# A change to a kernel

A Trainium2 kernel in raw Bass for eight cores. Each change is traced through the code before it is run; then its result is given, and at the end why.

## The inputs

From the reference program:

~~~python
kernel_name = 'mk_seq_preln_d1_jaxref_1024_8fc87c'
def setup_inputs(seed: int = 0):
    np.random.seed(seed)
    _w = jnp.asarray
    def _L0_attn_setup():
        import jax, jax.numpy as jnp
        import numpy as np
        import math
        N_HEADS, D_HEAD, D_MODEL = (16, 64, 1024)
        B, S = (4, 2048)
        NEG_MASK = -100000.0
        key = jax.random.key(seed)
        ks = jax.random.split(key, 9)
        bound = math.sqrt(6.0 / (D_MODEL + D_HEAD))
        def w(k):
            return jax.random.uniform(k, (N_HEADS, D_MODEL, D_HEAD), jnp.float32, -bound, bound)
        return {'x': jax.random.normal(ks[0], (B, S, D_MODEL), jnp.float32), 'Q_w': w(ks[1]), 'Q_b': jnp.zeros((N_HEADS, D_HEAD), jnp.float32), 'K_w': w(ks[2]), 'K_b': jnp.zeros((N_HEADS, D_HEAD), jnp.float32), 'V_w': w(ks[3]), 'V_b': jnp.zeros((N_HEADS, D_HEAD), jnp.float32), 'O_w': jax.random.uniform(ks[4], (N_HEADS, D_HEAD, D_MODEL), jnp.float32, -bound, bound), 'O_b': jnp.zeros((D_MODEL,), jnp.float32)}
    _L0_attn_in = _L0_attn_setup()
    def _L0_ffn_setup():
        import jax, jax.numpy as jnp
        import numpy as np
        B, S, D_MODEL, D_HIDDEN = (4, 2048, 1024, 4096)
        def act_quant(x):
            scale = 127.0 / jnp.clip(jnp.max(jnp.abs(x), axis=-1, keepdims=True), 1e-05)
            return jnp.clip(jnp.round(x * scale), -128, 127) / scale
        def weight_quant(w):
            scale = 1.0 / jnp.clip(jnp.mean(jnp.abs(w)), 1e-05)
            return jnp.clip(jnp.round(w * scale), -1, 1) / scale
        def bit_linear(x, w):
            xq = x + jax.lax.stop_gradient(act_quant(x) - x)
            wq = w + jax.lax.stop_gradient(weight_quant(w) - w)
            return jnp.einsum('bsd,hd->bsh', xq, wq)
        def depthwise_conv1d(x_bcl, w, b):
            y = jax.lax.conv_general_dilated(x_bcl, w, window_strides=(1,), padding=[(1, 1)], dimension_numbers=('NCH', 'OIH', 'NCH'), feature_group_count=x_bcl.shape[1])
            return y + b[None, :, None]
        key = jax.random.key(seed)
        ks = jax.random.split(key, 5)
        lim1 = 1.0 / np.sqrt(D_MODEL)
        lim2 = 1.0 / np.sqrt(D_HIDDEN)
        limc = 1.0 / np.sqrt(3.0)
        return {'x': jax.random.normal(ks[0], (B, S, D_MODEL), dtype=jnp.float32), 'w1': jax.random.uniform(ks[1], (D_HIDDEN, D_MODEL), jnp.float32, -lim1, lim1), 'conv_w': jax.random.uniform(ks[2], (D_HIDDEN, 1, 3), jnp.float32, -limc, limc), 'conv_b': jax.random.uniform(ks[3], (D_HIDDEN,), jnp.float32, -limc, limc), 'w2': jax.random.uniform(ks[4], (D_MODEL, D_HIDDEN), jnp.float32, -lim2, lim2)}
    _L0_ffn_in = _L0_ffn_setup()
    _d = {
        "L0_attn_x": _L0_attn_in["x"],
        "L0_attn_Q_w": _L0_attn_in["Q_w"],
        "L0_attn_Q_b": _L0_attn_in["Q_b"],
        "L0_attn_K_w": _L0_attn_in["K_w"],
        "L0_attn_K_b": _L0_attn_in["K_b"],
        "L0_attn_V_w": _L0_attn_in["V_w"],
        "L0_attn_V_b": _L0_attn_in["V_b"],
        "L0_attn_O_w": _L0_attn_in["O_w"],
        "L0_attn_O_b": _L0_attn_in["O_b"],
        "L0_ffn_w1": _L0_ffn_in["w1"],
        "L0_ffn_conv_w": _L0_ffn_in["conv_w"],
        "L0_ffn_conv_b": _L0_ffn_in["conv_b"],
        "L0_ffn_w2": _L0_ffn_in["w2"],
    }
    _x0 = _d["L0_attn_x"]
    _d["L0_attn_x"] = jax.random.normal(jax.random.fold_in(jax.random.key(seed), 1), (16, 2048, 1024), dtype=_x0.dtype)
    del _x0
    return _d
~~~

## The kernel

This version passes the check below. Parts that the changes do not touch are left out, as marked.

~~~python
import contextlib
import numpy as np
import concourse.bass as bass
import concourse.mybir as mybir
from concourse.bass_utils import run_bass_kernel_spmd
F32 = mybir.dt.float32
BF16 = mybir.dt.bfloat16
F8 = mybir.dt.float8e4
AF = mybir.ActivationFunctionType
ALU = mybir.AluOpType
AX = mybir.AxisListType
MAGIC = float(np.float32(3 * 2.0 ** 22))
D = 1024
# ... lines 14 to 16 left out
EPS = 1e-5
def build_program(nseq, S):
    NP = S // 512
    NT = S // 128
    nc = bass.Bass("TRN2", target_bir_lowering=False)
    def din(name, shape, dt=F32):
        return nc.dram_tensor(name, shape, dt, kind="ExternalInput").ap()
    t_x = din("x", [nseq, S, D])
    t_wq4 = din("wq4", [4, 128, 8192])
    t_qb = din("qbias", [128, 8])
    t_kb = din("kbias", [128, 8])
# ... lines 28 to 34 stand in the diff
    t_tri = din("trimask", [128, 128], BF16)
# ... lines 36 to 41 stand in the diff
        return es.enter_context(nc.semaphore(name))
    def sb(name, shape, dt):
        return es.enter_context(nc.sbuf_tensor(name, shape, dt))
    ident_bf = sb("c_idb", [128, 128], BF16)
    ident_f32 = sb("c_idf", [128, 128], F32)
    trimask = sb("c_tri", [128, 128], BF16)
    ones8s = sb("c_o8", [128, 64], BF16)
    ones128 = sb("c_on", [128, 128], F32)
    pasum = sb("c_pa", [128, 66], F32)
    qb_t = sb("c_qb", [128, 8], F32)
# ... lines 52 to 58 stand in the diff
    sw2_bc = sb("c_s2", [128, 1], F32)
    mw2_bc = sb("c_m2", [128, 1], F32)
    magic_bc = sb("c_mg", [128, 1], F32)
    mhalf = sb("c_mh", [128, 2], F32)
    nmagic_bc = sb("c_nmg", [128, 1], F32)
    const_in = sem("const_in")
    const_cast = sem("const_cast")
    with nc.Block() as blk:
        @blk.sync
        def _(sync):
            sync.dma_start(out=ident_bf[:, :], in_=t_idb[:, :]).then_inc(const_in, 16)
            sync.dma_start(out=ident_f32[:, :], in_=t_idf[:, :]).then_inc(const_in, 16)
            sync.dma_start(out=trimask[:, :], in_=t_tri[:, :]).then_inc(const_in, 16)
# ... lines 72 to 80 stand in the diff
            gpsimd.dma_start(out=ob_b[:, :], in_=t_ob.broadcast_to([128, D])).then_inc(const_cast, 16)
            gpsimd.wait_ge(const_cast, 32)
        @blk.vector
        def _(vector):
            vector.memset(ones128[:, :], 1.0)
# ... lines 86 to 94 stand in the diff
    a_var = sem("a_var")
    a_pow = sem("a_pow")
    a_norm = sem("a_norm")
    u_mm = sem("u_mm")
    u_ev = sem("u_ev")
    b_sq = sem("b_sq")
# ... lines 101 to 109 left out
    w_absload = [sem("w_absload0"), sem("w_absload1")]
    w_abs = sem("w_abs")
    g_sum = sem("g_sum")
    g_scale = sem("g_scale")
    q_load = [sem("q_load0"), sem("q_load1")]
    q_mul = sem("q_mul")
    q_clip = sem("q_clip")
    q_done = sem("q_done")
    q_store = [sem("q_store0"), sem("q_store1")]
# ... lines 119 to 126 stand in the diff
        if s == 0 and c == 2:
            us.append(("ws", 0))
# ... lines 129 to 135 left out
    class Schedule:
        def __init__(self, s):
# ... lines 138 to 158 left out
            for p in range(NP):
                n = 32 * (p + 1)
                if p < NP - 1:
# ... lines 162 to 167 stand in the diff
                for j in range(n):
# ... lines 169 to 191 left out
            for p in range(NP - 2):
                n = 32 * (p + 1)
                lo = max(self.end[("tp", 4 * p + 7)], step_no[(p, 0, 0)] + 1) + 1
# ... lines 195 to 216 stand in the diff
        c0 = s * NP
        with contextlib.ExitStack() as st:
            def alloc(name, shape, dt):
                return st.enter_context(nc.sbuf_tensor(f"{name}{s}", shape, dt))
            Q_sb = alloc("a_Q", [128, 8 * S], BF16)
# ... lines 222 to 233 stand in the diff
            zrec = alloc("b_zr", [128, 8], F32)
# ... lines 235 to 243 stand in the diff
            AVps = st.enter_context(nc.psum_tensor(f"b_av{s}", [128, 1024], F32))
            Fps = [st.enter_context(nc.psum_tensor(f"b_f{k}_{s}", [128, 512], F32)) for k in range(2)]
# ... lines 246 to 254 left out
            def mmn(u):
                return m_base[s] + sc.mm_no[u] + 1
# ... lines 257 to 259 left out
            def _(sync):
# ... lines 261 to 279 left out
                if s == 0:
                    for k in range(8):
# ... lines 282 to 298 stand in the diff
                    for k in range(4):
# ... lines 300 to 304 left out
                for r in range(2 * NP):
                    if s == 0 and r == 2:
                        for k in range(2):
# ... lines 308 to 320 stand in the diff
                            gpsimd.wait_ge(g_scale, i // 32 + 1)
                        gpsimd.wait_ge(q_load[i % 2], 16 * (i // 2 + 1))
                        gpsimd.tensor_scalar(qi, qi, sw[:, 0:1], MAGIC,
                                             ALU.mult, ALU.add).then_inc(q_mul, 1)
# ... lines 325 to 334 left out
            def _(tensor):
                def unit(u, a, b):
# ... lines 337 to 341 left out
                    for k in range(a, b):
# ... lines 343 to 352 left out
                                tensor.wait_ge(u_ev, ev(("tp", 4 * u[1] + 3)))
# ... lines 354 to 382 left out
                        elif kind == "o":
                            if k == 0:
                                tensor.wait_ge(u_ev, ev(("at", u[1] // 4, 7)))
                                tensor.wait_ge(a_oload, 16 * (s + 1))
# ... lines 387 to 392 stand in the diff
                                               start=True, stop=True)
                    if b == SIZE[kind] and kind not in ("qb", "kb"):
                        mm.then_inc(u_mm, 1)
# ... lines 396 to 446 left out
            def _(scalar):
# ... lines 448 to 465 left out
                def root(c):
                    scalar.wait_ge(b_prod, c0 + c + 1)
                    scalar.activation(smf[0:8, 4:5], smf[0:8, 3:4], AF.Sqrt).then_inc(b_sqrt, 1)
                def loads_at(slot):
# ... lines 470 to 477 left out
                    for n in sc.sums[slot]:
                        if n < 32:
# ... lines 480 to 492 stand in the diff
                    if hp == 0 and kc == 0:
                        scalar.wait_ge(u_ev, ev(("cb", p)))
# ... lines 495 to 508 left out
            def _(vector):
                def n_stats(c, b, i):
                    u, h = 4 * c + 2 * b + i // 2, i % 2
                    if h == 0:
                        vector.wait_ge(a_xload[u % 2], ld(u, False))
                    vector.bn_stats(bns[:, (b * 4 + i) * 6:(b * 4 + i + 1) * 6],
                                    xt[:, (u % 2) * D + h * 512:(u % 2) * D + (h + 1) * 512]).then_inc(a_stat, 1)
# ... lines 516 to 536 left out
                def n_norm(u):
                    b, i = (u % 4) // 2, u % 2
                    if u >= 2:
                        vector.wait_ge(u_mm, mmn(("tp", u - 2)))
                    vector.tensor_scalar(xh[:, i * D:(i + 1) * D], xt[:, i * D:(i + 1) * D],
                                         mv[:, b * 4 + 2 * i:b * 4 + 2 * i + 1],
                                         nst[:, b * 8 + 6 + i:b * 8 + 7 + i],
                                         ALU.subtract, ALU.mult).then_inc(a_norm, 1)
# ... lines 545 to 565 left out
                def evacuate(u):
# ... lines 567 to 620 left out
                    elif kind == "o":
                        h = u[2]
                        x0 = (u[1] % 2) * D + h * 512
                        vector.wait_ge(b_xob, s * NT + u[1] + 1)
                        if s == 0 and u[1] == 0 and h == 0:
# ... lines 626 to 637 stand in the diff
                            ti = 0 if u[0] == "qb" else 1
# ... lines 639 to 672 left out
                for i in range(NSTEP):
# ... lines 674 to 676 left out
# ... lines 677 to 682 stand in the diff
                            vector.reduce_sum(pasum[:, n:n + 1], wst[:, (n % 2) * D:(n % 2 + 1) * D],
# ... lines 684 to 724 stand in the diff
        if t + 2 < T:
            m_order += [("tp", 2 * t + 4), ("tp", 2 * t + 5), ("g", t + 2)]
    m_no = {e: n for n, e in enumerate(m_order)}
    MN = len(m_order)
    def w2_at(k):
        m = k - 32 - LAG
# ... lines 731 to 737 stand in the diff
        r0 = s * MN
        with contextlib.ExitStack() as st:
            def alloc(name, shape, dt):
                return st.enter_context(nc.sbuf_tensor(f"{name}{s}", shape, dt))
            hps = [st.enter_context(nc.psum_tensor(f"c_hp{k}_{s}", [128, 512], F32)) for k in range(3)]
# ... lines 743 to 750 stand in the diff
# ... lines 751 to 769 left out
            def mr(e):
# ... lines 771 to 779 stand in the diff
                                   ).then_inc(f_w2load[c], 16)
                for i in range(4 * T):
                    t, b = divmod(i, 4)
                    sync.wait_ge(f_fin, s * 4 * T + i + 1)
# ... lines 784 to 786 left out
                for b in range(4):
                    sync.wait_ge(f_out[b], 16 * T * (s + 1))
            @blk.gpsimd
            def _(gpsimd):
# ... lines 791 to 805 stand in the diff
            def _(tensor):
                def shared(e):
                    if r0 + m_no[e] > 0:
                        tensor.wait_ge(m_read, r0 + m_no[e])
                def norm_tp(u):
                    tensor.wait_ge(d_round, u0 + u + 1)
                    shared(("tp", u))
                    for c in range(8):
                        tp = tensor.transpose(mpb16[:, c * 128:(c + 1) * 128],
                                              cxm[:, (u % 2) * D + c * 128:(u % 2) * D + (c + 1) * 128],
                                              ident_bf[:, :])
                    tp.then_inc(d_tp, 1)
                def norm_g(j):
                    tensor.wait_ge(d_gdiag, j0 + j + 1)
                    shared(("g", j))
                    tensor.matmul(mps[:, 0:256], ones128[:, :], gdg[:, :],
# ... lines 822 to 833 stand in the diff
                                           xq[t % 4][:, fc * 258:(fc + 1) * 258],
                                           start=(fc == 0), stop=(fc == 7))
                    mm.then_inc(f_w1mm, 1)
# ... lines 837 to 844 stand in the diff
                                           Hr[:, (k % 4) * 258 + jj:(k % 4) * 258 + jj + 256],
                                           start=(jj == 0), stop=(jj == 2))
                    mm.then_inc(f_conv, 1)
# ... lines 848 to 862 left out
                def chain_a(t):
# ... lines 864 to 868 left out
                    tp.then_inc(f_ctp, 1)
                def chain_b(t):
                    tensor.wait_ge(f_s2, j0 + t + 1)
# ... lines 872 to 881 stand in the diff
# ... lines 882 to 899 left out
            def _(scalar):
                def silu(k):
                    scalar.wait_ge(f_conv, k0 + k + 1)
                    if k >= HB:
                        scalar.wait_ge(f_hmul, (k0 + k - HB) // 2 + 1)
                    sl = (k % HB) * 256
# ... lines 906 to 927 stand in the diff
# ... lines 928 to 934 left out
            def _(vector):
                def n_stats(j, i):
                    u, h = 2 * j + i // 2, i % 2
                    vector.bn_stats(bns[:, i * 6:(i + 1) * 6],
                                    x2[:, u * D + h * 512:u * D + (h + 1) * 512]).then_inc(d_stat, 1)
                def n_rstd(j):
                    vector.wait_ge(d_stat, 4 * (j0 + j + 1))
                    for i in range(2):
                        vector.bn_aggr(mv[:, 2 * i:2 * i + 2], bns[:, i * 12:(i + 1) * 12])
                    vector.drain()
                    vector.tensor_scalar_add(
                        nst.rearrange("p (a b) -> p a b", a=1)[:, :, 0:2],
                        mv.rearrange("p (i two) -> p two i", two=2)[:, 1:2, :], EPS
                    ).then_inc(d_var, 1)
                def n_newton(j):
                    vector.wait_ge(d_pow, j0 + j + 1)
                    vector.tensor_mul(nst[:, 4:6], nst[:, 2:4], nst[:, 2:4])
                    vector.drain()
                    vector.tensor_mul(nst[:, 4:6], nst[:, 4:6], nst[:, 0:2])
                    vector.drain()
                    vector.tensor_scalar(nst[:, 4:6], nst[:, 4:6], -0.5, 1.5, ALU.mult, ALU.add)
                    vector.drain()
                    vector.tensor_mul(nst[:, 6:8], nst[:, 2:4], nst[:, 4:6])
                    vector.drain()
                def n_norm(j, i):
                    u = 2 * j + i
                    if u >= 2:
                        vector.wait_ge(d_round, u0 + u - 1)
                    vector.tensor_scalar(cxt[:, i * D:(i + 1) * D], x2[:, u * D:(u + 1) * D],
                                         mv[:, 2 * i:2 * i + 1], nst[:, 6 + i:7 + i],
                                         ALU.subtract, ALU.mult).then_inc(d_norm, 1)
                def n_amax(j, i):
                    vector.wait_ge(d_norm, u0 + 2 * j + i + 1)
                    vector.reduce_max(nst[:, 8 + i:9 + i], cxt[:, i * D:(i + 1) * D],
                                      axis=AX.X, apply_absolute_value=True)
                def n_scale(j):
# ... lines 971 to 976 left out
                    vector.drain()
# ... lines 978 to 992 stand in the diff
                    if i == 0 and j > 0:
                        vector.tensor_copy(col(j - 1, 257, 258), src[:, :, 0:1])
                    if i == 1 and j + 1 < T:
# ... lines 996 to 1019 stand in the diff
                                      G1[t % 4][:, :]).then_inc(f_h, 1)
# ... lines 1021 to 1074 left out
                def final(t, b):
                    v, h = divmod(b, 2)
                    u = 2 * t + v
                    if j0 + t > 0:
                        vector.wait_ge(f_out[b], 16 * (j0 + t))
                    vector.wait_ge(f_w2mm, k0 + (t + 1) * 32)
                    vector.scalar_tensor_tensor(
                        obuf[:, b * 512:(b + 1) * 512], ops[:, b * 512:(b + 1) * 512],
# ... lines 1083 to 1101 stand in the diff
                    if fin_t >= 0:
# ... lines 1103 to 1122 left out
                    if j < T:
# ... lines 1124 to 1140 left out
                        if hc == 27 and j == T - 1:
# ... lines 1142 to 1150 stand in the diff
_CACHE = {}
# ... lines 1152 to 1156 left out
def kernel(L0_attn_x, L0_attn_Q_w, L0_attn_Q_b, L0_attn_K_w, L0_attn_K_b,
# ... lines 1158 to 1161 left out
    B, S, _ = x.shape
# ... lines 1163 to 1169 left out
    asf = lambda a: np.ascontiguousarray(np.asarray(a, dtype=np.float32))
    q4 = [asf(w).transpose(1, 0, 2).reshape(8, 128, 8, 128).transpose(1, 2, 0, 3).reshape(128, 8 * D)
          for w in (L0_attn_Q_w, L0_attn_K_w)]
    q4.append(asf(L0_attn_V_w).transpose(1, 0, 2).reshape(8, 128, 2, 512).transpose(1, 2, 0, 3).reshape(128, 8 * D))
# ... lines 1174 to 1179 stand in the diff
        "qbias": np.ascontiguousarray(asf(L0_attn_Q_b).reshape(8, 128).T),
# ... lines 1181 to 1187 stand in the diff
        "trimask": tri,
# ... lines 1189 to 1199 left out
~~~

## The check

Each version is built for the chip and then run in the instruction-level simulator with its race detector on. The run must end, and the outputs must be finite and agree with the reference within bounds. A version can fail by a data race, a semaphore race, a deadlock, NaN or inf, wrong values, a read of memory that it has not written, or a refusal by the build. The simulator fills memory that was never written with NaN and refuses most reads of bytes that still belong to an earlier tile.

## Change 1, to the kernel above

~~~diff
--- before.py
+++ after.py
@@ -28,7 +28,7 @@
     t_vb = din("vbias", [1, D])
     t_ob = din("obias", [1, D])
     t_w12 = din("w12", [64, 128, D])
-    t_cw = din("cw", [128, 96])
+    t_cdg = din("cdiag", [128, 96 * 128])
     t_cb = din("cb", [128, 32])
     t_idb = din("ident_bf", [128, 128], BF16)
     t_idf = din("ident_f32", [128, 128])
@@ -36,6 +36,7 @@
     t_o8 = din("ones8s", [128, 64], BF16)
     t_out = nc.dram_tensor("out", [nseq, S, D], F32, kind="ExternalOutput").ap()
     t_wb = nc.dram_tensor("wb_s", [4, 128, 8192], BF16, kind="Internal").ap()
+    t_dgb = nc.dram_tensor("dgb_s", [128, 96 * 128], BF16, kind="Internal").ap()
     t_w12q = nc.dram_tensor("w12q_s", [8, 128, 8, D], F8, kind="Internal").ap()
     es = contextlib.ExitStack()
     def sem(name):
@@ -52,7 +53,6 @@
     kb_t = sb("c_kb", [128, 8], F32)
     vb_b = sb("c_vb", [128, D], BF16)
     ob_b = sb("c_ob", [128, D], BF16)
-    cw_t = sb("c_cw", [128, 96], F32)
     cb_t = sb("c_cb", [128, 32], F32)
     sw1_bc = sb("c_s1", [128, 1], F32)
     mw1_bc = sb("c_m1", [128, 1], F32)
@@ -72,9 +72,8 @@
             sync.dma_start(out=ones8s[:, :], in_=t_o8[:, :]).then_inc(const_in, 16)
             sync.dma_start(out=qb_t[:, :], in_=t_qb[:, :]).then_inc(const_in, 16)
             sync.dma_start(out=kb_t[:, :], in_=t_kb[:, :]).then_inc(const_in, 16)
-            sync.dma_start(out=cw_t[:, :], in_=t_cw[:, :]).then_inc(const_in, 16)
             sync.dma_start(out=cb_t[:, :], in_=t_cb[:, :]).then_inc(const_in, 16)
-            sync.wait_ge(const_in, 128)
+            sync.wait_ge(const_in, 112)
         @blk.gpsimd
         def _(gpsimd):
             gpsimd.dma_start(out=vb_b[:, :], in_=t_vb.broadcast_to([128, D])).then_inc(const_cast, 16)
@@ -86,9 +85,39 @@
             vector.memset(magic_bc[:, :], MAGIC)
             vector.memset(mhalf[:, :], -0.5)
             vector.memset(nmagic_bc[:, :], -MAGIC)
+    d_stat = sem("d_stat")
+    d_var = sem("d_var")
+    d_pow = sem("d_pow")
+    d_norm = sem("d_norm")
+    d_scale = sem("d_scale")
+    d_magic = sem("d_magic")
+    d_round = sem("d_round")
+    d_tp = sem("d_tp")
+    d_gdiag = sem("d_gdiag")
+    d_gbc = sem("d_gbc")
+    m_read = sem("m_read")
+    f_w1load = [sem(f"f_w1load{k}") for k in range(8)]
+    f_w2load = [sem(f"f_w2load{k}") for k in range(2)]
+    f_dgload = [sem(f"f_dgload{k}") for k in range(8)]
+    f_w1mm = sem("f_w1mm")
+    f_h = sem("f_h")
+    f_conv = sem("f_conv")
+    f_silu = sem("f_silu")
+    f_mx = sem("f_mx")
+    f_max = sem("f_max")
+    f_ctp = sem("f_ctp")
+    f_s2 = sem("f_s2")
+    f_s2bc = sem("f_s2bc")
+    f_hmul = sem("f_hmul")
+    f_hq = sem("f_hq")
+    f_w2mm = sem("f_w2mm")
+    f_fin = sem("f_fin")
+    f_out = [sem(f"f_out{k}") for k in range(4)]
+    T = S // 256
     a_wload_of = [[sem(f"a_wload{r}_{k}") for k in range(8)] for r in range(nseq)]
     a_wstore = sem("a_wstore")
     a_ocast = sem("a_ocast")
+    a_dcast = sem("a_dcast")
     a_oload = sem("a_oload")
     a_xload = [sem("a_xload0"), sem("a_xload1")]
     a_stat = sem("a_stat")
@@ -119,8 +148,8 @@
     steps = [(p, hp, kc) for p in range(NP) for hp in range(8) for kc in range(4 * (p + 1))]
     step_no = {e: i for i, e in enumerate(steps)}
     NSTEP = len(steps)
-    SIZE = {"tp": 8, "q": 8, "k": 8, "v": 8, "qb": 8, "kb": 8, "cb": 1, "at": 4, "o": 8, "ws": 1}
-    COST = {"tp": 0.3, "at": 0.3, "cb": 0.5, "ws": 0.5}
+    SIZE = {"tp": 8, "q": 8, "k": 8, "v": 8, "qb": 8, "kb": 8, "cb": 1, "at": 4, "o": 8, "ws": 1, "nt": 8, "ng": 1}
+    COST = {"tp": 0.3, "at": 0.3, "cb": 0.5, "ws": 0.5, "nt": 0.3, "ng": 2.0}
     def chunk_units(c, s):
         us = [("tp", 4 * c + j) for j in range(4)]
         us += [("q", c, oc) for oc in range(8)] + [("k", c, oc) for oc in range(8)]
@@ -162,6 +191,8 @@
                     queue = chunk_units(p + 1, s)
                 else:
                     queue = [("o", u, h) for u in range(4 * p) for h in range(2)]
+                    for j in range(2):
+                        queue[16 + 6 * j:16 + 6 * j] = [("nt", 2 * j), ("nt", 2 * j + 1), ("ng", j)]
                 total = sum(SIZE[u[0]] * COST.get(u[0], 1.0) for u in queue) + 8 * 4 * 0.3
                 rate = (total - 16) / (n - 4 if p < NP - 1 else n)
                 credit = 0.0
@@ -195,22 +226,29 @@
                 hi = step_no[(p, 0, 0)] + n * 7 // 10
                 for k in range(14):
                     self.norm[lo + (hi - lo) * k // 13].append((p + 2, k))
+            self.norm2 = [[] for _ in range(NSTEP + 2)]
+            for j in range(2):
+                lo = self.end[("o", 2 * j + 1, 1)] + 1
+                if j == 1:
+                    lo = max(lo, self.first[("nt", 0)] - 6)
+                hi = self.first[("nt", 2 * j)]
+                for k in range(11):
+                    self.norm2[lo + (hi - lo) * k // 11].append((j, k))
             self.sums = [[] for _ in range(NSTEP + 2)]
             if s == 0:
                 s1, s2 = step_no[(1, 0, 0)] + 1, step_no[(2, 0, 0)] + 1
-                self.sums[0] += [0, 1, 2, 3]
                 for k in range(16):
-                    self.sums[1 + 2 * k].append(4 + k)
-                for k in range(12):
-                    self.sums[s1 + 2 * k].append(20 + k)
-                for k in range(8):
-                    self.sums[s1 + 34 + 3 * k].append(32 + k)
-                for k in range(24):
-                    self.sums[s2 + 3 * k].append(40 + k)
+                    self.sums[1 + 2 * k].append(k)
+                    self.sums[s1 + 15 * k // 8].append(16 + k)
+                for k in range(6):
+                    self.sums[s1 + 44 + 3 * k].append(32 + k)
+                for k in range(26):
+                    self.sums[s2 + 3 * k].append(38 + k)
+                assert self.end[("ws", 0)] < s1 + 50 and self.end[("ws", 1)] > s2 + 75
     sched = [Schedule(s) for s in range(nseq)]
     u_base = [sum(len(sched[r].no) for r in range(s)) for s in range(nseq)]
     m_base = [sum(len(sched[r].mm_no) for r in range(s)) for s in range(nseq)]
-    def stage_attn(s, x2):
+    def stage_attn(s, x2, xqr, G1r):
         sc = sched[s]
         e0 = s * NSTEP
         g0 = s * NP * 8
@@ -222,12 +260,9 @@
             K_sb = alloc("a_K", [128, 8 * S], BF16)
             V_sb = alloc("a_V", [128, NT * NH * 65], BF16)
             VOW = alloc("a_vo", [128, 8192], BF16)
-            xhat = alloc("a_xh", [128, 4096], BF16)
             xt = alloc("a_xt", [128, 2 * D], F32)
-            xh = alloc("a_xm", [128, 2 * D], BF16)
             ptil = alloc("b_pt", [128, 4 * 1024], BF16)
             atok = alloc("b_at", [128, 2 * 512], BF16)
-            qsq = alloc("b_sq", [128, 4 * 512], BF16)
             Cbias = alloc("b_cb", [128, 16], F32)
             smf = alloc("b_sm", [128, 8], F32)
             diag8 = alloc("b_d8", [128, 8], F32)
@@ -235,9 +270,14 @@
             bns = alloc("a_bn", [128, 48], F32)
             mv = alloc("a_mv", [128, 8], F32)
             nst = alloc("a_ns", [128, 16], F32)
-            wst = qst = qout = None
+            xhat = xqr[:, 0:4096]
+            qsq = xqr[:, 2 * 2064:2 * 2064 + 2048]
+            xh = xqr[:, 3 * 2064:3 * 2064 + 2048]
+            gdg = xqr[:, 3 * 2064:3 * 2064 + 512].bitcast(F32)
+            n2s = alloc("c_n2", [128, 56], F32)
+            wst = alloc("q_ws", [128, 2 * D], F32)
+            qst = qout = None
             if s == 0:
-                wst = alloc("q_ws", [128, 2 * D], F32)
                 qst = alloc("q_st", [128, 2 * D], F32)
                 qout = alloc("q_ou", [128, 2 * D], F8)
             Lps = st.enter_context(nc.psum_tensor(f"b_lp{s}", [128, 2048], F32))
@@ -282,17 +322,23 @@
                         sync.wait_ge(a_wload[k], 16)
                     for i4, W in ((0, QW), (1, KW), (2, VOW)):
                         sync.dma_start(out=t_wb[i4], in_=W[:, :]).then_inc(a_wstore, 16)
-                    for i in range(66):
-                        if i >= 2:
-                            sync.wait_ge(q_done, i - 1)
-                            sync.dma_start(out=t_w12q[(i - 2) // 8, :, (i - 2) % 8],
-                                           in_=qout[:, (i % 2) * D:(i % 2 + 1) * D]
-                                           ).then_inc(q_store[i % 2], 16)
-                        if i < 64:
+                    for i in range(2):
+                        sync.dma_start(out=qst[:, i * D:(i + 1) * D], in_=t_w12[i]).then_inc(q_load[i], 16)
+                    for i in range(64):
+                        n = 34 + i
+                        if n < 64:
+                            sync.wait_ge(w_abs, n - 1)
+                            sync.dma_start(out=wst[:, (n % 2) * D:(n % 2 + 1) * D],
+                                           in_=t_w12[n]).then_inc(w_absload[n % 2], 16)
+                        sync.wait_ge(q_done, i + 1)
+                        sync.dma_start(out=t_w12q[i // 8, :, i % 8],
+                                       in_=qout[:, (i % 2) * D:(i % 2 + 1) * D]).then_inc(q_store[i % 2], 16)
+                        if i + 2 < 64:
                             sync.dma_start(out=qst[:, (i % 2) * D:(i % 2 + 1) * D],
-                                           in_=t_w12[i]).then_inc(q_load[i % 2], 16)
+                                           in_=t_w12[i + 2]).then_inc(q_load[i % 2], 16)
                     sync.wait_ge(q_store[0], 16 * 32)
                     sync.wait_ge(q_store[1], 16 * 32)
+                    sync.wait_ge(a_dcast, 16)
             @blk.gpsimd
             def _(gpsimd):
                 if s == 0:
@@ -308,13 +354,26 @@
                             gpsimd.dma_start(out=VOW[:, k * 4096:(k + 1) * 4096],
                                              in_=t_wq4[2, :, k * 4096:(k + 1) * 4096]
                                              ).then_inc(a_wload[6 + k], 16)
+                    if s == 0 and r == 5:
                         gpsimd.dma_start(out=t_wb[3], in_=t_wq4[3]).then_inc(a_ocast, 16)
+                        gpsimd.dma_start(out=t_dgb, in_=t_cdg).then_inc(a_dcast, 16)
                     gpsimd.wait_ge(a_var, s * 2 * NP + r + 1)
                     b = (r % 2) * 8
                     gpsimd.tensor_tensor(nst[:, b + 2:b + 4], nst[:, b:b + 2], mhalf[:, 0:2],
                                          ALU.pow).then_inc(a_pow, 1)
+                def root2(j):
+                    gpsimd.wait_ge(d_var, s * T + j + 1)
+                    gpsimd.tensor_tensor(n2s[:, 26:28], n2s[:, 24:26], mhalf[:, 0:2],
+                                         ALU.pow).then_inc(d_pow, 1)
+                if s == 1:
+                    root2(0)
+                    root2(1)
                 if s == 0:
                     for i in range(64):
+                        if i == 40:
+                            root2(0)
+                        if i == 44:
+                            root2(1)
                         sw = sw1_bc if i < 32 else sw2_bc
                         qi = qst[:, (i % 2) * D:(i % 2 + 1) * D]
                         if i % 32 == 0:
@@ -387,6 +446,15 @@
                             mm = tensor.matmul(F[:, :], Q_sb[:, k * S + u[1] * 128:k * S + (u[1] + 1) * 128],
                                                VOW[:, k * 1024 + u[2] * 512:k * 1024 + (u[2] + 1) * 512],
                                                start=(k == 0), stop=last)
+                        elif kind == "nt":
+                            if k == 0:
+                                tensor.wait_ge(d_round, s * NT + u[1] + 1)
+                            mm = tensor.transpose(Fb[:, k * 128:(k + 1) * 128],
+                                                  Q_sb[:, k * S + u[1] * 128:k * S + (u[1] + 1) * 128],
+                                                  ident_bf[:, :])
+                        elif kind == "ng":
+                            tensor.wait_ge(d_gdiag, s * T + u[1] + 1)
+                            mm = tensor.matmul(F[:, 0:256], ones128[:, :], gdg[:, :], start=True, stop=True)
                         else:
                             tensor.wait_ge(g_sum, u[1] + 1)
                             mm = tensor.matmul(F[:, 0:1], ones128[:, :], pasum[:, 64 + u[1]:65 + u[1]],
@@ -480,13 +548,12 @@
                             scalar.wait_ge(w_absload[n % 2], 16 * (n // 2 + 1))
                             w = wst[:, (n % 2) * D:(n % 2 + 1) * D]
                             scalar.activation(w, w, AF.Abs, accum_out=pasum[:, n:n + 1]).then_inc(w_abs, 1)
-                        if n + 2 < 64:
                             sum_load(n + 2)
+                loads_at(0)
+                root(0)
                 if s == 0:
                     sum_load(0)
                     sum_load(1)
-                loads_at(0)
-                root(0)
                 for i in range(NSTEP):
                     p, hp, kc = steps[i]
                     o = max(kc - 4 * p, 0) * 128
@@ -626,12 +693,99 @@
                             vector.wait_ge(a_wstore, 48)
                         vector.tensor_tensor(x2[:, u[1] * D + h * 512:u[1] * D + (h + 1) * 512],
                                              xt[:, x0:x0 + 512], F[:, :], ALU.add).then_inc(u_ev, 1)
+                    elif kind == "nt":
+                        j, i = divmod(u[1], 2)
+                        src = Fb.rearrange("p (c t) -> p c t", c=8)
+                        def col(jj, a, b):
+                            return xqr[:, jj * 2064:(jj + 1) * 2064].rearrange("p (c t) -> p c t", c=8)[:, :, a:b]
+                        if i == 0 and j > 0:
+                            vector.tensor_copy(col(j - 1, 257, 258), src[:, :, 0:1])
+                        if i == 1:
+                            vector.tensor_copy(col(j + 1, 0, 1), src[:, :, 127:128])
+                        vector.tensor_copy(col(j, 1 + i * 128, 129 + i * 128), src).then_inc(u_ev, 1)
+                    elif kind == "ng":
+                        j = u[1]
+                        if j > 0:
+                            vector.tensor_copy(G1r[:, j * 258 - 1:j * 258], F[:, 0:1])
+                        vector.tensor_copy(G1r[:, (j + 1) * 258:(j + 1) * 258 + 1], F[:, 255:256])
+                        vector.tensor_copy(G1r[:, j * 258 + 1:j * 258 + 257], F[:, 0:256]).then_inc(u_ev, 1)
                     else:
                         mw, sw = ((mw1_bc, sw1_bc), (mw2_bc, sw2_bc))[u[1]]
                         vector.tensor_scalar(mw[:, :], F[:, 0:1], 1.0 / (HID * D), 1e-5,
                                              ALU.mult, ALU.max).then_inc(u_ev, 1)
                         vector.drain()
                         vector.reciprocal(sw[:, :], mw[:, :]).then_inc(g_scale, 1)
+                def norm2_part(j, k):
+                    bn2, ve, ro, tt, rs = n2s[:, 0:24], n2s[:, 24:26], n2s[:, 26:28], n2s[:, 28:30], n2s[:, 30:32]
+                    mv2, am, iv, sc2, gg = n2s[:, 32:36], n2s[:, 36:38], n2s[:, 38:40], n2s[:, 40:42], n2s[:, 42:44]
+                    t0 = s * NT + 2 * j
+                    if k < 2:
+                        u = 2 * j + k
+                        if k == 0 and j > 0:
+                            vector.wait_ge(d_gdiag, s * T + j)
+                        for h in range(2):
+                            vector.bn_stats(bn2[:, (2 * k + h) * 6:(2 * k + h + 1) * 6],
+                                            x2[:, u * D + h * 512:u * D + (h + 1) * 512]).then_inc(d_stat, 1)
+                    elif k == 2:
+                        vector.wait_ge(d_stat, 4 * (s * T + j + 1))
+                        for i in range(2):
+                            vector.bn_aggr(mv2[:, 2 * i:2 * i + 2], bn2[:, i * 12:(i + 1) * 12])
+                        vector.drain()
+                        vector.tensor_scalar_add(
+                            n2s.rearrange("p (a b) -> p a b", a=1)[:, :, 24:26],
+                            mv2.rearrange("p (i two) -> p two i", two=2)[:, 1:2, :], EPS).then_inc(d_var, 1)
+                    elif k == 3:
+                        vector.wait_ge(d_pow, s * T + j + 1)
+                        vector.tensor_mul(tt, ro, ro)
+                        vector.drain()
+                        vector.tensor_mul(tt, tt, ve)
+                        vector.drain()
+                        vector.tensor_scalar(tt, tt, -0.5, 1.5, ALU.mult, ALU.add)
+                        vector.drain()
+                        vector.tensor_mul(rs, ro, tt)
+                        vector.drain()
+                    elif k < 6:
+                        i = k - 4
+                        if j > 0:
+                            vector.wait_ge(d_round, t0 - 1 + i)
+                        vector.tensor_scalar(wst[:, i * D:(i + 1) * D], x2[:, (2 * j + i) * D:(2 * j + i + 1) * D],
+                                             mv2[:, 2 * i:2 * i + 1], rs[:, i:i + 1],
+                                             ALU.subtract, ALU.mult).then_inc(d_norm, 1)
+                    elif k < 8:
+                        i = k - 6
+                        vector.wait_ge(d_norm, t0 + i + 1)
+                        vector.reduce_max(am[:, i:i + 1], wst[:, i * D:(i + 1) * D],
+                                          axis=AX.X, apply_absolute_value=True)
+                    elif k == 8:
+                        vector.drain()
+                        vector.tensor_scalar_max(am, am, 1e-5)
+                        vector.drain()
+                        vector.reciprocal(iv, am)
+                        vector.tensor_scalar(gg, am, mw1_bc[:, 0:1], 1.0 / 127.0, ALU.mult, ALU.mult)
+                        vector.drain()
+                        vector.tensor_single_scalar(sc2, iv, 127.0, ALU.mult)
+                        vector.drain()
+                        if j == 0:
+                            vector.wait_ge(u_mm, mmn(("tp", NT - 1)))
+                        else:
+                            vector.wait_ge(u_mm, mmn(("ng", j - 1)))
+                        for i in range(2):
+                            dg = vector.tensor_single_scalar(gdg[:, i * 128:(i + 1) * 128], ident_f32[:, :],
+                                                             gg[:, i:i + 1], ALU.mult)
+                        dg.then_inc(d_gdiag, 1)
+                    elif k == 9:
+                        for i in range(2):
+                            vector.tensor_scalar(wst[:, i * D:(i + 1) * D], wst[:, i * D:(i + 1) * D],
+                                                 sc2[:, i:i + 1], MAGIC, ALU.mult, ALU.add).then_inc(d_magic, 1)
+                    else:
+                        for i in range(2):
+                            u = 2 * j + i
+                            vector.wait_ge(d_magic, t0 + i + 1)
+                            vector.wait_ge(u_mm, mmn(("o", u, 1)))
+                            vector.tensor_single_scalar(
+                                Q_sb.rearrange("p (c t) -> p c t", c=8)[:, :, u * 128:(u + 1) * 128],
+                                wst[:, i * D:(i + 1) * D].rearrange("p (c t) -> p c t", c=8),
+                                -MAGIC, ALU.add).then_inc(d_round, 1)
                 def slot_units(slot):
                     for u, a, b in sc.slots[slot]:
                         if u[0] in ("qb", "kb"):
@@ -677,6 +831,11 @@
                     slot_units(i + 1)
                     for c, k in sc.norm[i + 1]:
                         norm_part(c, k)
+                    for j, k in sc.norm2[i + 1]:
+                        if (j, k) == (0, 0):
+                            vector.memset(xqr[:, 0:2064].rearrange("p (c t) -> p c t", c=8)[:, :, 0:1], 0.0)
+                            vector.memset(G1r[:, 0:1], 0.0)
+                        norm2_part(j, k)
                     for n in sc.sums[i + 1]:
                         if n >= 32:
                             vector.wait_ge(w_absload[n % 2], 16 * (n // 2 + 1))
@@ -684,41 +843,10 @@
                                               axis=AX.X, apply_absolute_value=True).then_inc(w_abs, 1)
                 normalise(NP * 8 - 1)
                 slot_units(NSTEP + 1)
-    d_stat = sem("d_stat")
-    d_var = sem("d_var")
-    d_pow = sem("d_pow")
-    d_norm = sem("d_norm")
-    d_scale = sem("d_scale")
-    d_magic = sem("d_magic")
-    d_round = sem("d_round")
-    d_tp = sem("d_tp")
-    d_gdiag = sem("d_gdiag")
-    d_gbc = sem("d_gbc")
-    m_read = sem("m_read")
-    f_w1load = [sem(f"f_w1load{k}") for k in range(4)]
-    f_w2load = [sem(f"f_w2load{k}") for k in range(2)]
-    f_dg = sem("f_dg")
-    f_w1mm = sem("f_w1mm")
-    f_h = sem("f_h")
-    f_conv = sem("f_conv")
-    f_silu = sem("f_silu")
-    f_mx = sem("f_mx")
-    f_max = sem("f_max")
-    f_ctp = sem("f_ctp")
-    f_s2 = sem("f_s2")
-    f_s2bc = sem("f_s2bc")
-    f_hmul = sem("f_hmul")
-    f_hq = sem("f_hq")
-    f_w2mm = sem("f_w2mm")
-    f_fin = sem("f_fin")
-    f_out = [sem(f"f_out{k}") for k in range(4)]
-    T = S // 256
     KS = T * 32
     LAG = 7
     HB = 44
     m_order = []
-    for j in range(2):
-        m_order += [("tp", 2 * j), ("tp", 2 * j + 1), ("g", j)]
     for t in range(T + 1):
         if t > 0:
             m_order += [("ca", t - 1), ("cb", t - 1)]
@@ -731,7 +859,7 @@
         if m % 32 == 0 or not 0 <= m < KS:
             return []
         return [m - 1, m] if m % 32 == 1 else [m]
-    def stage_ffn(s, x2):
+    def stage_ffn(s, x2, xqr, G1r):
         k0 = s * KS
         j0 = s * T
         u0 = s * NT
@@ -743,8 +871,8 @@
             ops = st.enter_context(nc.psum_tensor(f"c_op{s}", [128, 2048], F32))
             mps = st.enter_context(nc.psum_tensor(f"c_mp{s}", [128, 512], F32))
             mpb16 = mps[:, :].bitcast(BF16)
-            xq = [alloc(f"c_xq{k}_", [128, 8 * 258], BF16) for k in range(4)]
-            G1 = [alloc(f"c_g1{k}_", [128, 258], F32) for k in range(4)]
+            xq = [xqr[:, k * 2064:(k + 1) * 2064] for k in range(4)]
+            G1 = [G1r[:, k * 258:(k + 1) * 258] for k in range(4)]
             w1r = alloc("c_w1r", [128, 32 * 1024], F8)
             w2r = alloc("c_w2r", [128, 32 * 1024], F8)
             dgb = alloc("c_dg", [128, 32 * 384], BF16)
@@ -771,9 +899,11 @@
                 return r0 + m_no[e] + 1
             @blk.sync
             def _(sync):
-                for c in range(4):
-                    sync.dma_start(out=w1r[:, c * 8192:(c + 1) * 8192].rearrange("p (l m) -> p l m", l=8),
-                                   in_=t_w12q[c]).then_inc(f_w1load[c], 16)
+                for c in range(8):
+                    sync.dma_start(out=w1r[:, c * 4096:(c + 1) * 4096].rearrange("p (l m) -> p l m", l=4),
+                                   in_=t_w12q[c // 2, :, (c % 2) * 4:(c % 2 + 1) * 4]).then_inc(f_w1load[c], 16)
+                    sync.dma_start(out=dgb[:, c * 1536:(c + 1) * 1536],
+                                   in_=t_dgb[:, c * 1536:(c + 1) * 1536]).then_inc(f_dgload[c], 16)
                 for c in range(2):
                     sync.dma_start(out=w2r[:, c * 16384:(c + 1) * 16384].rearrange("p (c l m) -> p c l m", c=2, l=8),
                                    in_=t_w12q[4 + 2 * c:6 + 2 * c].rearrange("c p l m -> p c l m")
@@ -791,15 +921,6 @@
                 def root(j):
                     gpsimd.wait_ge(d_var, j0 + j + 1)
                     gpsimd.tensor_tensor(nst[:, 2:4], nst[:, 0:2], mhalf[:, 0:2], ALU.pow).then_inc(d_pow, 1)
-                root(0)
-                for hc in range(32):
-                    if hc == 4:
-                        root(1)
-                    for jj in range(3):
-                        dg = gpsimd.tensor_single_scalar(
-                            dgb[:, hc * 384 + jj * 128:hc * 384 + (jj + 1) * 128], ident_f32[:, :],
-                            cw_t[:, jj * 32 + hc:jj * 32 + hc + 1], ALU.mult)
-                    dg.then_inc(f_dg, 1)
                 for j in range(2, T):
                     root(j)
             @blk.tensor
@@ -822,12 +943,12 @@
                                   start=True, stop=True).then_inc(d_gbc, 1)
                 def w1_chunk(k):
                     t, hc = divmod(k, 32)
-                    if hc == 0:
+                    if hc == 0 and t > 0:
                         tensor.wait_ge(m_read, mr(("g", min(t + 1, T - 1))))
                     if k >= 3:
                         tensor.wait_ge(f_silu, k0 + k - 2)
-                    if t == 0 and hc % 8 == 0:
-                        tensor.wait_ge(f_w1load[hc // 8], 16 * (s + 1))
+                    if t == 0 and hc % 4 == 0:
+                        tensor.wait_ge(f_w1load[hc // 4], 16 * (s + 1))
                     for fc in range(8):
                         mm = tensor.matmul(hps[k % 3][:, 0:258],
                                            w1r[:, hc * 1024 + fc * 128:hc * 1024 + (fc + 1) * 128],
@@ -837,8 +958,8 @@
                 def conv(k):
                     hc = k % 32
                     tensor.wait_ge(f_h, k0 + k + 1)
-                    if k < 32:
-                        tensor.wait_ge(f_dg, s * 32 + k + 1)
+                    if k < 32 and hc % 4 == 0:
+                        tensor.wait_ge(f_dgload[hc // 4], 16 * (s + 1))
                     for jj in range(3):
                         mm = tensor.matmul(hps[k % 3][:, 0:256],
                                            dgb[:, hc * 384 + jj * 128:hc * 384 + (jj + 1) * 128],
@@ -872,10 +993,6 @@
                     shared(("cb", t))
                     tensor.matmul(mps[:, 0:256], ones128[:, :], sdg[:, :],
                                   start=True, stop=True).then_inc(f_s2bc, 1)
-                for j in range(2):
-                    norm_tp(2 * j)
-                    norm_tp(2 * j + 1)
-                    norm_g(j)
                 for k in range(KS + 32 + LAG):
                     t, hc = divmod(k, 32)
                     if k < KS:
@@ -906,22 +1023,17 @@
                     scalar.activation(Hb2[:, sl:sl + 256], hps[k % 3][:, 0:256], AF.Silu,
                                       bias=cb_t[:, k % 32:k % 32 + 1]).then_inc(f_silu, 1)
                 def magic(j, i):
-                    scalar.wait_ge(d_scale, j0 + j + 1)
+                    scalar.wait_ge(d_scale, s * (T - 2) + j - 1)
                     scalar.activation(cxt[:, i * D:(i + 1) * D], cxt[:, i * D:(i + 1) * D],
                                       AF.Identity, scale=nst[:, 14 + i:15 + i],
                                       bias=magic_bc[:, 0:1]).then_inc(d_magic, 1)
                 def rnd(j, i):
                     u = 2 * j + i
                     scalar.wait_ge(d_magic, u0 + u + 1)
-                    if u >= 2:
-                        scalar.wait_ge(d_tp, u0 + u - 1)
+                    if u >= 6:
+                        scalar.wait_ge(d_tp, s * (NT - 4) + u - 5)
                     scalar.activation(cxm[:, i * D:(i + 1) * D], cxt[:, i * D:(i + 1) * D],
                                       AF.Identity, bias=nmagic_bc[:, 0:1]).then_inc(d_round, 1)
-                for j in range(2):
-                    magic(j, 0)
-                    magic(j, 1)
-                    rnd(j, 0)
-                    rnd(j, 1)
                 for k in range(KS + 1):
                     t, hc = divmod(k, 32)
                     if k > 0:
@@ -978,15 +1090,15 @@
                     vector.tensor_single_scalar(nst[:, 14:16], nst[:, 12:14], 127.0,
                                                 ALU.mult).then_inc(d_scale, 1)
                 def n_gdiag(j):
-                    if j > 0:
-                        vector.wait_ge(d_gbc, j0 + j)
+                    if j > 2:
+                        vector.wait_ge(d_gbc, s * (T - 2) + j - 2)
                     for i in range(2):
                         dg = vector.tensor_single_scalar(gdg[:, i * 128:(i + 1) * 128], ident_f32[:, :],
                                                          nst[:, 16 + i:17 + i], ALU.mult)
                     dg.then_inc(d_gdiag, 1)
                 def n_evac(u):
                     j, i = divmod(u, 2)
-                    vector.wait_ge(d_tp, u0 + u + 1)
+                    vector.wait_ge(d_tp, s * (NT - 4) + u - 3)
                     src = mpb16.rearrange("p (c t) -> p c t", c=8)
                     def col(jj, a, b):
                         return xq[jj % 4].rearrange("p (c t) -> p c t", c=8)[:, :, a:b]
@@ -996,24 +1108,15 @@
                         vector.tensor_copy(col(j + 1, 0, 1), src[:, :, 127:128])
                     vector.tensor_copy(col(j, 1 + i * 128, 129 + i * 128), src).then_inc(m_read, 1)
                 def n_gcopy(j):
-                    vector.wait_ge(d_gbc, j0 + j + 1)
+                    vector.wait_ge(d_gbc, s * (T - 2) + j - 1)
                     if j > 0:
                         vector.tensor_copy(G1[(j - 1) % 4][:, 257:258], mps[:, 0:1])
                     if j + 1 < T:
                         vector.tensor_copy(G1[(j + 1) % 4][:, 0:1], mps[:, 255:256])
                     vector.tensor_copy(G1[j % 4][:, 1:257], mps[:, 0:256]).then_inc(m_read, 1)
-                def norm_ready(j):
-                    n_rstd(j)
-                    n_newton(j)
-                    n_norm(j, 0)
-                    n_norm(j, 1)
-                    n_amax(j, 0)
-                    n_amax(j, 1)
-                    n_scale(j)
-                    n_gdiag(j)
                 def evac(k):
                     t = k // 32
-                    if k % 32 == 0:
+                    if k % 32 == 0 and t > 0:
                         vector.wait_ge(m_read, mr(("g", min(t + 1, T - 1))))
                     vector.wait_ge(f_w1mm, k0 + k + 1)
                     vector.tensor_mul(Hr[:, (k % 4) * 258:(k % 4 + 1) * 258], hps[k % 3][:, 0:258],
@@ -1083,19 +1186,6 @@
                         g2b[:, (t % 2) * 2 + v:(t % 2) * 2 + v + 1],
                         x2[:, u * D + h * 512:u * D + (h + 1) * 512],
                         ALU.mult, ALU.add).then_inc(f_fin, 1)
-                vector.memset(xq[0].rearrange("p (c t) -> p c t", c=8)[:, :, 0:1], 0.0)
-                vector.memset(G1[0][:, 0:1], 0.0)
-                for j in range(2):
-                    for i in range(4):
-                        n_stats(j, i)
-                    if j == 1:
-                        n_evac(0)
-                        n_evac(1)
-                        n_gcopy(0)
-                    norm_ready(j)
-                n_evac(2)
-                n_evac(3)
-                n_gcopy(1)
                 for k in range(KS + 32 + LAG + 1):
                     t, hc = divmod(k, 32)
                     fin_t = (k - 32 - LAG - 32) // 32 if (k - 32 - LAG) % 32 == 0 and k >= 64 + LAG else -1
@@ -1142,9 +1232,11 @@
                             vector.memset(xq[(T - 1) % 4].rearrange("p (c t) -> p c t", c=8)[:, :, 257:258], 0.0)
                             vector.memset(G1[(T - 1) % 4][:, 257:258], 0.0)
     for s in range(nseq):
-        with nc.sbuf_tensor(f"x2_{s}", [128, NT * D], BF16, side="right") as x2:
-            stage_attn(s, x2)
-            stage_ffn(s, x2)
+        with nc.sbuf_tensor(f"x2_{s}", [128, NT * D], BF16, side="right") as x2, \
+             nc.sbuf_tensor(f"xq_{s}", [128, 4 * 2064], BF16, side="right") as xqr, \
+             nc.sbuf_tensor(f"g1_{s}", [128, 4 * 258], F32, side="right") as G1r:
+            stage_attn(s, x2, xqr, G1r)
+            stage_ffn(s, x2, xqr, G1r)
     es.close()
     nc.finalize()
     return nc
@@ -1174,6 +1266,9 @@
     q4.append(asf(L0_attn_O_w).reshape(8, 128, D).transpose(1, 0, 2).reshape(128, 8 * D))
     w1r = asf(L0_ffn_w1).reshape(32, 128, 8, 128).transpose(0, 3, 2, 1).reshape(32, 128, D)
     w2r = asf(L0_ffn_w2).T.reshape(32, 128, D)
+    cdg = np.zeros((128, 32, 3, 128), np.float32)
+    lane = np.arange(128)
+    cdg[lane, :, :, lane] = asf(L0_ffn_conv_w).reshape(32, 128, 3).transpose(1, 0, 2)
     common = {
         "wq4": np.ascontiguousarray(np.stack(q4)),
         "w12": np.ascontiguousarray(np.concatenate([w1r, w2r])),
@@ -1181,7 +1276,7 @@
         "kbias": np.ascontiguousarray(asf(L0_attn_K_b).reshape(8, 128).T),
         "vbias": asf(L0_attn_V_b).reshape(1, D),
         "obias": asf(L0_attn_O_b).reshape(1, D),
-        "cw": np.ascontiguousarray(asf(L0_ffn_conv_w).reshape(32, 128, 3).transpose(1, 2, 0).reshape(128, 96)),
+        "cdiag": cdg.reshape(128, 96 * 128),
         "cb": np.ascontiguousarray(asf(L0_ffn_conv_b).reshape(32, 128).T),
         "ident_bf": np.eye(128, dtype=ml_dtypes.bfloat16),
         "ident_f32": np.eye(128, dtype=np.float32),
~~~

### Trace

1. The hunks, in order.
   - Inputs: `cw` becomes `cdiag` [128, 12288]. DRAM `dgb_s` is added and `cw_t` goes. `const_in` ends at 112.
   - The `d_*`, `f_*` and `m_read` semaphores move up. There are 8 `f_w1load`, 8 `f_dgload` and one `a_dcast`; `f_dg` goes.
   - Units `nt` and `ng` join the last attention phase, with `norm2` parts and a new `sums` timetable.
   - `xhat`, `qsq`, `xh` and `gdg` become views of `xqr`. `n2s` is new, and `wst` exists for both s.
   - Sync now loads sums 34 to 63. Gpsimd casts `t_dgb` and runs `root2`.
   - Tensor and vector gain the `nt`, `ng` and `norm2_part` code.
   - The FFN loses its j = 0, 1 prologue and its Pool-built diagonals, and its counts shift.
   - The host builds `cdg`.

2. Constants. Seven sync loads remain (idb, idf, tri, o8, qb, kb, cb), and 7*16 = 112. `cdg[lane, :, :, lane]` has shape (128, 32, 3), which matches the transposed weights. Column `hc*384 + jj*128 + lane` is what `conv` reads. This closes.

3. Space in attention, s = 0, in bytes per partition with small tiles rounded to 32.
   - Constants: 6464.
   - Q, K, V, VOW: 32768 + 32768 + 33280 + 16384 = 115200.
   - xt 8192, ptil 8192, atok 2048, small tiles with n2s 672, wst 8192, qst 8192, qout 2048 = 37536.
   - x2 32768, xqr 16512, G1r 4128 = 53408.
   - Total: 212608. The Trainium skill (SBUF) gives about 208 KiB usable.
   - QW and KW do not appear in the printed allocations. They would not have fitted beside x2 before the change either, so they must share; `wait_ge(a_wstore, 48)` before the first x2 write agrees.
   The margin is about 200 bytes, so it fits. The FFN only loses `cw_t`.

4. Are the views of `xqr` free when the new code writes there? `xhat` covers 0:4096, that is xq[0] and most of xq[1]. Its last readers are the chunk 3 units of phase 2. The memset at norm2 (0,0) comes a slot after `end[("o",1,1)]`, and vector has by then waited on `u_mm` of later PE work. `col(2, 0, 1)` falls in `qsq`, whose last `cb` is consumed before phase 3. `gdg` lies in `xh`, and its first write waits `mmn(("tp", NT - 1))`, the last reader. Its byte offset is 12384, a multiple of 4. This closes.

5. Sums and weight quantisation (NP = 4; phases start at steps 0, 32, 96, 192). Scalar sums 0 to 31 end at slot 33+28 = 61. Vector sums 32 to 37 stand at 77, 80, ..., 92, and 38 to 63 run from 97 to 172. Sync at i = 0 waits `w_abs` >= 33, met at slot 77, loads 34, then waits `q_done` 1. That needs `g_scale` 1 from `ws 0`, asserted before slot 83. Sum 35 at slot 86 needs the load at i = 1, which needs `q_done` 1. No cycle arises. Load 63 is at i = 29 and needs only first-half quantisation. The second half needs `ws 1`, asserted after 172.

6. Can `ws 0` reach PE before `g_sum`? It is appended after the tp, q and k units, about 138 cost units into a queue running at about 3.6 per slot, so near slot 70, after 61. The credit code is left out. Load 34 reuses `wst` slot 0 after w_abs 33, so sum 32 is finished, and load 32 with it. Two queues raise `w_absload[0]`, but never at once. This closes.

7. Gpsimd. `r == 5` issues two casting DMAs, which the DMA page allows on this queue only. Sync's `wait_ge(a_dcast, 16)` completes `t_dgb` before the FFN block loads it. `root2(0)` at i = 40 waits d_var 1 from phase 3. Vector needs nothing from the quantiser by then except `d_pow`, and i < 40 needs only ws 1. For s = 1, `root2` follows the r loop. No cycle.

8. Counts per sequence (T = 8, NT = 16). `d_stat` is 4 per j, `d_var`, `d_pow` and `d_gdiag` 1 per j, and `d_norm`, `d_magic` and `d_round` 2 per j, over all j. So the bases `s*T` and `s*NT` hold. `d_scale` and `d_gbc` now count j = 2..7: for j = 2 the wait is `s*6 + 1`. `d_tp` counts u = 4..15: u = 4 waits `s*12 + 1`, and `rnd` at u = 6 waits 1, the transpose of u = 4. `n_gdiag` at j = 3 waits 1. `m_order` begins with g 2, and the t = 0 waits are dropped because the block boundary orders them. All agree.

9. `norm2_part` dependencies. bn_stats to bn_aggr passes `d_stat`; aggr to add has a drain; `ve` and `ro` pass `d_pow`; the Newton chain drains each link. `wst` to reduce passes `d_norm`, reduce to `am` has a drain, `sc2` and `gg` have drains, and round waits `d_magic`. `Q_sb` is overwritten after `mmn(("o", u, 1))`. For j = 1, `wst` half i waits `d_round` t0-1+i, the rounding of the same half for j = 0. `gdg` waits `ng 0`. These close.

10. Is x2 ordered into `bn_stats`? The writer is the `o` evacuation on vector, with `u_ev`; parts 0 and 1 have no `u_ev` wait. Part (0,0) reads tile 0. o(1,1) reuses the F buffer of o(0,1) if the two `Fps` alternate, so PE's wait on `u_ev` covers tile 0. Part (0,1) reads tile 1, last written by o(1,1). The rate is (215.2 - 16)/128 = 1.56 per slot, about five slots per `o` unit. The twelve units up to `nt 0` give about 62 slots, so (0,1) falls near six slots after that write. Other vector instructions stand between, at least the o(2,0) evacuation and two bn_stats.

11. Does that leave a race? The skill's VectorE page measures that one intervening DVE op removes the stale read, so the data are right. A formal edge may come through the reload of `xt` after o(1,1) and vector's `a_xload` wait, or through a drain in `normalise`. Those lines are left out, so this stays possible, not shown. For j = 1 the parts start six slots before `nt 0`, far behind o(3,1).

12. `nt` and `ng`. PE waits `d_round` u+1 and `d_gdiag` j+1. Part 10 sits at `lo + (hi-lo)*10//11`, before `hi = first[nt]`, so PE waits only on earlier vector slots. The queue index 22 puts nt 2 after three more `o` units, about 26 slots for j = 1. The bf16 transpose fills one 2 KiB bank. `ng` uses 256 fp32 columns. Edge columns: G1r 258, then 257 and 516, and xq columns 0 and 257, match the old `n_evac` and `n_gcopy`.

13. FFN loads. Each of 8 chunks brings four hc of w1 and 1536 columns of `dgb`. The waits at `hc % 4 == 0` name `hc // 4` with 16*(s+1). `root(j)` starts at 2, as vector's remaining waits do. This closes.

14. Weighing. No certain fault was found. The riskiest new access is the `bn_stats` read of x2 tile 1 in part (0,1), closed in data by in-order VectorE with intervening ops, and formally only through left-out lines. The tight SBUF total comes second, with about 200 bytes to spare. The forecast is a pass, with a data race as the main alternative.

Verdict before the run: it passes the check (chance of passing: 66 in 100).

### Result

The version passed the check. It also gave the right result on a Trainium2 chip.

## Why change 1 passed

A near version deadlocked:

~~~text
DeadlockException: Deadlock detected!
simulate(): machine quiescent with 5 timeline(s) still parked — deadlock:
  Core 0: ACT waits for DVE, DVE waits for PE, PE waits for ACT.
  Core 0: ACT is stuck at I-13676 (EventSemaphore, just before kernel.py:1027): d_scale (Sem106) is 1 and must be >= 3. DVE I-14745 (TensorScalarPtr, kernel.py:1090) would add 1, but comes 205 instructions after I-14540, where DVE is stuck; 10 more instructions would add to it.
[cut]
~~~

From that version to this one:

~~~diff
--- before.py
+++ after.py
@@ -1024,5 +1024,5 @@
                                       bias=cb_t[:, k % 32:k % 32 + 1]).then_inc(f_silu, 1)
                 def magic(j, i):
-                    scalar.wait_ge(d_scale, j0 + j + 1)
+                    scalar.wait_ge(d_scale, s * (T - 2) + j - 1)
                     scalar.activation(cxt[:, i * D:(i + 1) * D], cxt[:, i * D:(i + 1) * D],
                                       AF.Identity, scale=nst[:, 14 + i:15 + i],
~~~

The easiest place to break was a count that lost its first increments. The parent's `n_scale` raised `d_scale` for every j. The change removes `norm_ready`, which called it for j = 0 and 1, and its replacement, `norm2_part` at `k == 8`, writes `sc2` in `n2s` without touching `d_scale`. Only j = 2 to 7 still raise it: six per sequence, twelve in all.

So the wait must be `scalar.wait_ge(d_scale, s * (T - 2) + j - 1)`. At s = 0, j = 2 that is 1, what `n_scale(2)` gives. At s = 1, j = 2 it is 7, the first increment after the six before it.

The near version differs only in this line. Its `j0 + j + 1` asks for 3 at s = 0, j = 2, and the message shows ACT with `d_scale` at 1 "and must be >= 3". DVE I-14745 plus 10 more instructions make the eleven increments still to come, which agrees with twelve. They stand behind a DVE wait on PE, and PE waits on ACT: the cycle in the message. The rule, that a wait may count only increments that are still issued and that do not themselves depend on its passing, comes from code and message. `d_tp` and `d_gbc` were shifted likewise: `s * (NT - 4) + u - 3` and `s * (T - 2) + j - 1`. `d_norm`, `d_magic` and `d_round` keep their bases because `norm2_part` raises them.

The trace in hindsight. The forecast was right. Step 8 decided it: it lists `d_scale` as counting j = 2..7 and gets `s*6 + 1` for j = 2, the line the near version lacks. Step 14 nevertheless ranks the `bn_stats` read of x2 as the riskiest access. One statement in step 8 is false: `m_order` now begins with `("tp", 4)` and `("tp", 5)`, and `("g", 2)` is only its third entry; the counts in that step do not depend on it. Steps 3, 6, 10 and 11 rest partly on left-out lines: where QW and KW lie, the credit code, the alternation of `Fps`, and a formal edge into `bn_stats`. The result settles that the build finds room and that the detector reports no race on x2 in that run; it does not show which line orders that read. The correct chip run agrees with the trace.

To carry over. When the first iterations of a loop move to another stage, list for each semaphore whether the new code still raises it, and recompute each remaining wait's base and offset from the increments left, for the first trip of each sequence.
